# A change to a kernel

A Trainium2 kernel in raw Bass. Each change is traced through the code before it is run; then its result is given, and at the end why.

## The inputs

From the reference program:

~~~python
kernel_name = 'mk_adaln_d2_jaxref_r8_ab4df4'
~~~

The reference program's inputs, by name, type and shape:

~~~text
L0_attn_x: float32 [4, 1024, 128]
L0_attn_Wi: float32 [512, 128]
L0_attn_conv_w: float32 [256, 1, 4]
L0_attn_conv_b: float32 [256]
L0_attn_Wx: float32 [96, 256]
L0_attn_Wdt: float32 [256, 64]
L0_attn_bdt: float32 [256]
L0_attn_A_log: float32 [256, 16]
L0_attn_Dp: float32 [256]
L0_attn_Wo: float32 [128, 256]
L0_ffn_router_w: float32 [8, 128]
L0_ffn_w_gate: float32 [8, 256, 128]
L0_ffn_w_up: float32 [8, 256, 128]
L0_ffn_w_down: float32 [8, 128, 256]
L0_c: float32 [4, 128]
L0_wmod: float32 [128, 768]
L1_attn_W_in: float32 [128, 772]
L1_attn_conv_w: float32 [512, 4]
L1_attn_conv_b: float32 [512]
L1_attn_dt_bias: float32 [4]
L1_attn_A_log: float32 [4]
L1_attn_D: float32 [4]
L1_attn_rms_w: float32 [256]
L1_attn_W_out: float32 [256, 128]
L1_attn_ln_g: float32 [128]
L1_attn_ln_b: float32 [128]
L1_ffn_gate_w: float32 [8, 128]
L1_ffn_gate_b: float32 [8]
L1_ffn_expert_bias: float32 [8]
L1_ffn_w1: float32 [8, 128, 512]
L1_ffn_b1: float32 [8, 512]
L1_ffn_w2: float32 [8, 512, 128]
L1_ffn_b2: float32 [8, 128]
L1_c: float32 [4, 128]
L1_wmod: float32 [128, 768]
~~~

## The kernel

This version passes the check below. Parts that the changes do not touch are left out, as marked.

~~~python
from contextlib import ExitStack
import concourse.bass as bass
from concourse import mybir
ALU = mybir.AluOpType
ACT = mybir.ActivationFunctionType
F32 = mybir.dt.float32
BF16 = mybir.dt.bfloat16
F16 = mybir.dt.float16
AX = mybir.AxisListType.X
P = 128
NBATCH = 4
SEQ = 1024
TOKENS = NBATCH * SEQ
TILES = TOKENS // P
BT = SEQ // P
COL = 512
# ... lines 17 to 26 left out
NE = 8
# ... lines 28 to 31 left out
CHOICES = (2, 1)
WAVES = 2
WAVE_TILES = TILES // WAVES
WAVE_SLOTS = WAVE_TILES + NE - 1
SLOTS = (CHOICES[0] * TILES + NE, WAVES * WAVE_SLOTS)
# ... lines 37 to 43 left out
def mamba(nc, a, m):
    UNITS = 2 * N0
    TOTAL = NBATCH * UNITS
    BS, CS, BUS, HS, DS, XS = 4, 5, 7, 6, 5, 3
    LEAD = 3
# ... lines 49 to 73 left out
    ROWS, STORE_ROWS, LOAD_ROWS, WEIGH_OUT, FIRST_MOD, LAYER1 = 3, 11, 13, 18, 3, 8
# ... lines 75 to 121 left out
    with ExitStack() as ctx:
        sb = lambda name, shape, dt=F32: ctx.enter_context(nc.sbuf_tensor("ma_" + name, shape, dt))
        sem = lambda name: m.kept.enter_context(nc.semaphore("ma_" + name))
# ... lines 125 to 144 left out
        first_x, mod_loaded, taps_loaded, x_loaded, rest_loaded = (
            sem(n) for n in "first_x mod_loaded taps_loaded x_loaded rest_loaded".split())
        mod_done, prep, act_prep, pool_prep, xn_done, rows_moved = (
            sem(n) for n in "mod_done prep act_prep pool_prep xn_done rows_moved".split())
        (piece_done, piece_read, silu_done, z_silu_done, soft_step, ln_done, delta_done, u_done, stored, bu_done,
         decay_done, scan_done, product_done, pool_product_done, acc_done, yg_done, out_done, x_done, wo_done,
         counted, chain, var_log, rstd_done, shift_done, hat_done, logits_done, logits_read, act_carry,
         pool_carry) = (
            sem(n) for n in ("piece_done piece_read silu_done z_silu_done soft_step ln_done delta_done u_done stored "
# ... lines 154 to 156 left out
        loaded_b = [sem(f"loaded_b{i}") for i in range(BS)]
        loaded_c = [sem(f"loaded_c{i}") for i in range(CS)]
# ... lines 159 to 182 left out
        def _(sp):
# ... lines 184 to 198 left out
            def load_c(g):
# ... lines 200 to 205 left out
                sp.dma_start(row_c[g % CS][:], rows[b][2 * n + 1, col(c)].partition_broadcast(P)
                             ).then_inc(loaded_c[g % CS], 16)
# ... lines 208 to 627 left out
        def _(pool):
# ... lines 629 to 639 left out
            def times_c(g):
                n = g % N0
                pool.wait_ge(loaded_c[g % CS], 16 * (g // CS + 1))
# ... lines 643 to 647 left out
                pool.tensor_tensor(hs[:], hs[:], both(row_c[g % CS]), ALU.mult).then_inc(pool_product_done, 1)
# ... lines 649 to 669 left out
            def prepare_small():
                pool.wait_ge(rest_loaded, 16 * 10)
                pool.tensor_scalar(m.count128[:], m.count[:, 0:TILES], float(P), None, ALU.mult).then_inc(pool_prep, 1)
# ... lines 673 to 699 left out
        def _(dve):
# ... lines 701 to 718 left out
            def times_c(g, j):
# ... lines 720 to 725 left out
                dve.wait_ge(loaded_c[g % CS], 16 * (g // CS + 1))
                dve.tensor_tensor(h[g % HS][:, j, :], decay[s % DS][:], row_c[g % CS][:], ALU.mult).then_inc(product_done, 1)
# ... lines 728 to 750 left out
            def settle():
                dve.wait_ge(prep, preps[0])
# ... lines 753 to 820 left out
            for b in range(NBATCH):
                more = b + 1 < NBATCH
                for s in range(UNITS):
# ... lines 824 to 830 left out
                    for c in range(NCOL):
                        of = b - c
# ... lines 833 to 856 left out
def route(nc, a, m, layer):
    choices = CHOICES[layer]
    slots = SLOTS[layer]
# ... lines 860 to 862 left out
    MARK = 8
# ... lines 864 to 866 left out
    with ExitStack() as ctx:
        sb = lambda name, shape, dt=F32: ctx.enter_context(nc.sbuf_tensor(tag + name, shape, dt))
        sem = lambda name: m.kept.enter_context(nc.semaphore(tag + name))
        ahead_ps = ctx.enter_context(nc.psum_tensor(tag + "ahead_ps", [P, TILES * NE], F32))
        total_ps = ctx.enter_context(nc.psum_tensor(tag + "total_ps", [P, TILES * NE], F32))
        R = [P, TILES, NE]
# ... lines 873 to 884 left out
        take_ps = ctx.enter_context(nc.psum_tensor(tag + "take_ps", [P, slots], F32))
# ... lines 886 to 891 left out
        step, chosen_done, counted, marked, taken, split, spot_step = (
# ... lines 893 to 895 left out
        if layer == 0:
# ... lines 897 to 899 left out
            raw_loaded = sem("raw_loaded")
# ... lines 901 to 903 left out
            moment_step, root_step, hat_done, act_hat_done, turned, written, lg_done, back_done, back_read = (
                sem(n) for n in "moment_step root_step hat_done act_hat_done turned written lg_done back_done "
# ... lines 906 to 908 left out
        def _(pe):
            if layer == 0:
                for r in range(2):
# ... lines 912 to 914 left out
                    tr.then_inc(turned, 1)
# ... lines 916 to 941 left out
        def _(act):
            if layer == 0:
# ... lines 944 to 951 left out
                for r in range(2):
                    act.wait_ge(turned, r + 1)
# ... lines 954 to 969 left out
        def _(dve):
            steps = m.route_steps
            def step_of(ins):
                steps[0] += 1
                ins.then_inc(step, 1)
            def settle():
                dve.wait_ge(step, steps[0])
# ... lines 977 to 1021 left out
            ahead = ahead_ps[:].rearrange("p (t e) -> p t e", t=TILES)
# ... lines 1023 to 1038 left out
            where = m.where[:, 0:choices, :]
# ... lines 1040 to 1047 left out
            for k in range(choices):
                for g in range(TILES // MARK):
                    T = slice(g * MARK, (g + 1) * MARK)
                    of = k * (TILES // MARK) + g
                    before = marks + own_marks(of)
                    A, B = [P, MARK, P], [P, MARK, slots]
                    dve.tensor_tensor(in_slot[:, k, T, :], m.counth[:, 0:slots].unsqueeze(1).broadcast_to(B),
                                      slot[:, k, T].unsqueeze(2).broadcast_to(B), ALU.is_equal).then_inc(marked, 1)
                    if of not in by_act:
                        dve.tensor_tensor(at_spot[:, k, T, :], m.counth[:].unsqueeze(1).broadcast_to(A),
                                          spot[:, k, T].unsqueeze(2).broadcast_to(A), ALU.is_equal).then_inc(marked, 1)
# ... lines 1059 to 1094 left out
def sorted_experts(nc, m, layer):
    slots = SLOTS[layer]
    FB = (F0 if layer == 0 else F1) // P
    UP = 2 * F0 if layer == 0 else F1
    width = WIDTH[layer]
    GROUP, READ = 4, 8
    ROWS, AHEAD, WS, HS = 8, 4, 7, 3
    tag = f"s{layer}_"
    with ExitStack() as ctx:
        sb = lambda name, shape, dt=F32: ctx.enter_context(nc.sbuf_tensor(tag + name, shape, dt))
        sem = lambda name: m.sems["so_" + name]
        base = layer * SLOTS[0]
        ps = lambda name: [ctx.enter_context(nc.psum_tensor(f"{tag}{name}{i}", [P, COL], F32)) for i in range(2)]
# ... lines 1108 to 1114 left out
        copied, turned, turn_read, up_done, act_done, ht_done, out_done, out_read = (
            sem(n) for n in "copied turned turn_read up_done act_done ht_done out_done out_read".split())
        fetched = [sem(f"fetched{i}") for i in range(ROWS)]
        stored = [sem(f"stored{i}") for i in range(2)]
        block = ctx.enter_context(nc.Block())
        @block.gpsimd
        def _(pool):
            pool.wait_ge(m.rows_stored, 16 * NBATCH * (layer + 1))
            for s in range(slots):
                if s >= AHEAD:
                    pool.wait_ge(turned, base + s - AHEAD + 1)
                pool.indirect_dma_start(rows[s % ROWS][:], None, m.xs[layer], bass.IndirectOffsetOnAxis(
                    ap=m.take[:, s:s + 1], axis=0)).then_inc(fetched[s % ROWS], 16)
        @block.tensor
        def _(pe):
            def turn(s):
                pe.wait_ge(fetched[s % ROWS], 16 * ((base + s) // ROWS + 1))
                if s >= 2:
                    pe.wait_ge(turn_read, base + s - 1)
                pe.transpose(xt_ps[s % 2][:, 0:P], rows[s % ROWS][:], m.ident[:]).then_inc(turned, 1)
            def widen(s):
                pe.wait_ge(copied, base + s + 1)
                pe.wait_ge(turn_read, base + s + 1)
                if s >= 2:
                    pe.wait_ge(ht_done, base + s - 1)
# ... lines 1140 to 1143 left out
            def narrow(s):
                pe.wait_ge(ht_done, base + s + 1)
                if s >= 2:
                    pe.wait_ge(out_read, base + s - 1)
# ... lines 1148 to 1151 left out
            for i in range(slots + 3):
                if i < slots:
                    turn(i)
                if 1 <= i < slots + 1:
# ... lines 1156 to 1159 left out
        def _(act):
            def read_turned(s):
                act.wait_ge(turned, base + s + 1)
                if s >= 2:
                    act.wait_ge(up_done, base + s - 1)
                act.activation(xt[s % 2][:], xt_ps[s % 2][:, 0:P], ACT.Copy).then_inc(turn_read, 1)
            def activate(s):
                act.wait_ge(up_done, base + s + 1)
                if layer == 0:
                    if s >= 2:
                        act.wait_ge(ht_done, base + s - 1)
                    act.activation(act_g[s % 2][:], up_ps[s % 2][:, 0:F0], ACT.Silu).then_inc(act_done, 1)
                else:
                    if s >= HS:
                        act.wait_ge(out_done, base + s - HS + 1)
# ... lines 1175 to 1178 left out
            for i in range(slots + 1):
                if i < slots:
# ... lines 1181 to 1184 left out
        def _(dve):
            registers = [dve.alloc_register(f"{tag}owner{i}") for i in range(READ)]
            def copy_weights(s):
                if s % READ == 0:
                    dve.load(registers, m.owner[0:1, s:s + READ])
                if s >= WS:
                    dve.wait_ge(out_read, base + s - WS + 1)
                expert = dve.snap(registers[s % READ], min_val=0, max_val=NE - 1)
                dve.tensor_copy(w[s % WS][:], m.w[layer][:, bass.ds(expert, 1), :].rearrange("p o f -> p (o f)")
                                ).then_inc(copied, 1)
            def multiply(s):
                dve.wait_ge(act_done, base + s + 1)
                if s >= HS:
                    dve.wait_ge(out_done, base + s - HS + 1)
                dve.tensor_tensor(ht[s % HS][:], up_ps[s % 2][:, F0:2 * F0], act_g[s % 2][:], ALU.mult
                                  ).then_inc(ht_done, 1)
            def read_out(s):
                g, t = s // GROUP, s % GROUP
                if t == 0 and g >= 2:
                    dve.wait_ge(stored[g % 2], 16 * (base // (2 * GROUP) + g // 2))
                dve.wait_ge(out_done, base + s + 1)
                dst = outs[g % 2][:, t, :]
                if layer == 0:
                    dve.tensor_copy(dst, out_ps[s % 2][:, 0:P]).then_inc(out_read, 1)
                else:
                    dve.wait_ge(copied, base + s + 1)
                    dve.tensor_tensor(dst, out_ps[s % 2][:, 0:P], w[s % WS][:, 2 * F1 + FB:2 * F1 + FB + P], ALU.add
                                      ).then_inc(out_read, 1)
            copy_weights(0)
            copy_weights(1)
            for i in range(slots + 4):
                if layer == 0 and 1 <= i < slots + 1:
# ... lines 1217 to 1219 left out
                if i + 2 < slots:
                    copy_weights(i + 2)
        @block.sync
        def _(sp):
            for g in range(slots // GROUP):
                sp.wait_ge(out_read, base + (g + 1) * GROUP)
                sp.dma_start(m.ys[layer][g * GROUP * P:(g + 1) * GROUP * P, :].rearrange("(q p) d -> p q d", p=P),
                             outs[g % 2][:]).then_inc(stored[g % 2], 16)
            for r in range(2):
                sp.wait_ge(stored[r], 16 * ((base + slots) // (2 * GROUP)))
def middle(nc, a, m):
# ... lines 1231 to 1233 left out
    GROUP, GROUPS, FETCH = 4, 2, 4
    CONV = (2, 3)
    GATHERS = (2, 2, 2, 2, 2, 2, 2, 2)
    FIRST_GATHERS = (0, 0, 2, 2, 3, 3, 3, 3)
    SILU = 6
    CS, AHEAD = 3, 4
# ... lines 1240 to 1246 stand in the diff
        out = []
        if s == 0 and valid(b - 2):
            out += [("n11", b - 2, 0), ("n11", b - 2, 1)]
        if s == 5 and valid(b + 2):
# ... lines 1251 to 1286 left out
    updates = lambda T: T // BT * UPDATES + min(T % BT, UPDATES)
    upfreed = lambda T: T // BT * UPDATES + max(T % BT - 1, 0)
    states = lambda T: T // BT * UPDATES + max(T % BT, 1) - 1
    with ExitStack() as ctx:
        sb = lambda name, shape, dt=F32: ctx.enter_context(nc.sbuf_tensor("mi_" + name, shape, dt))
        two = lambda name, shape: [sb(f"{name}{i}", shape) for i in range(2)]
        sem = lambda name: m.kept.enter_context(nc.semaphore("mi_" + name))
# ... lines 1294 to 1298 left out
        ahead_ps, total_ps = list_ps[:, 0:WAVE_TILES * NE], list_ps[:, P:P + WAVE_TILES * NE]
        take_ps, last_lg_ps = list_ps[:, 2 * P:2 * P + WAVE_SLOTS], list_ps[:, 3 * P:3 * P + BT * NE]
# ... lines 1301 to 1318 left out
        WS, HS, ROWS, AHEAD_ROWS, READ, FB = 7, 3, 8, 4, 8, F1 // P
# ... lines 1320 to 1327 left out
        at_spot = overlay("at_spot", [P, WAVE_TILES, P], F16, at)
        in_slot = overlay("in_slot", [P, WAVE_TILES, WAVE_SLOTS], F16, at + 2 * WAVE_TILES * P)
        at += 2 * WAVE_TILES * P + 1024
        val, upto, spot_place = (overlay(n, [P, WAVE_TILES, NE], F32, at + i * 4 * WAVE_TILES * NE)
                                 for i, n in enumerate(("val", "upto", "spot_place")))
        assert at + 3 * 4 * WAVE_TILES * NE <= nc.sbuf_base
        at = (nc.sbuf_base + 31) // 32 * 32
        raw1 = sb("raw1", [P, PAD + SEQ])
        sum_rows = [overlay(f"sum_rows{i}", [P, GROUP, P], F32, at + i * 4 * COL) for i in range(2)]
        at = (nc.sbuf_base + 31) // 32 * 32
        outs = two("outs", [P, BT, P])
        expert_outs = [overlay(f"expert_outs{i}", [P, GROUP, P], F32, at + i * 4 * COL) for i in range(2)]
        xbc, sz, raw = [xbc0, xbc1], [sz0, sz1], [raw0, raw1]
        sum_rows += two("sum_rows_", [P, GROUP, P])
        rows_in = [sb(f"rows_in{i}", [P, P]) for i in range(ROWS)]
        xt = two("xt", [P, P])
        chosen = sb("chosen", [P, WAVE_TILES, NE], BF16)
        picked, past = sb("picked", [P, WAVE_TILES, NE]), sb("past", [P, NE, WAVE_TILES])
        first, spots, spot_below = (sb(n, [P, WAVE_TILES]) for n in ("first", "spots", "spot_below"))
        used, upto_e, start = (sb(n, [P, NE]) for n in ("used", "upto_e", "start"))
        past_tile, owner = sb("past_tile", [1, WAVE_SLOTS, NE]), sb("owner", [1, WAVE_SLOTS])
        parts = sb("parts", [P, 2, WAVE_TILES], mybir.dt.uint32)
        slot, spot = (sb(n, [P, WAVE_TILES], F16) for n in ("slot", "spot"))
        gm, bt = two("gm", [P, P]), two("bt", [P, P])
        xdt, xdd, S = (two(n, [P, HEADS, HD]) for n in ("xdt", "xdd", "S"))
        yv, yq = two("yv", [P, HALVES, P]), two("yq", [P, HALVES, P])
        DT = [P, BT, HEADS]
        dt, dA, cum, elast, dtl = (two(n, DT) for n in ("dt", "dA", "cum", "elast", "dtl"))
        dtv, dte, lt = (sb(n, DT) for n in ("dtv", "dte", "lt"))
        cs = [sb(f"cs{i}", H4) for i in range(CS)]
        row_sb = sb("row_sb", [BT * HEADS, P])
        rows = [nc.dram_tensor(f"cs_rows{b}", (BT * HEADS, P), F32).ap() for b in range(NBATCH)]
# ... lines 1360 to 1364 left out
        R = [P, TILES, NE]
        keep, below, ex = (c[:].rearrange("p h l -> p (h l)")[:, 0:TILES * NE].rearrange("p (t e) -> p t e", t=TILES) for c in cs)
        total = sb("total", [P, TILES])
        names = ("piece_done piece_read silu_done conv_step combined small hats_done n10_var n10_rstd n10_xn "
                 "ln_var ln_rstd ln_shift ln_applied n11_var n11_rstd n11_xn added "
                 "dt_done dtv_done dt_step soft_done dA_done sums_done cum_done exps_done dtl_done "
                 "g_done gm_done row_read row_stored cdec_done rel_done dec_done tr_done xdt_done xdd_done bt_done cts_done m_done "
                 "st_done s_done y_done yd_done yg_done yq_done sq_done o_done rms_var rms_rstd rms_done lg_done lg_read "
                 "x_done below_done ex_done").split()
        (piece_done, piece_read, silu_done, conv_step, combined, small, hats_done, n10_var, n10_rstd, n10_xn,
         ln_var, ln_rstd, ln_shift, ln_applied, n11_var, n11_rstd, n11_xn, added,
         dt_done, dtv_done, dt_step, soft_done, dA_done, sums_done, cum_done, exps_done, dtl_done,
         g_done, gm_done, row_read, row_stored, cdec_done, rel_done, dec_done, tr_done, xdt_done, xdd_done, bt_done, cts_done, m_done,
         st_done, s_done, y_done, yd_done, yg_done, yq_done, sq_done, o_done, rms_var, rms_rstd, rms_done, lg_done, lg_read,
         x_done, below_done, ex_done) = (sem(n) for n in names)
        cs_loaded = [sem(f"cs_loaded{i}") for i in range(CS)]
        fetched = [sem(f"fetched{i}") for i in range(FETCH)]
        copied, turned, turn_read, up_done, ht_done, out_done, out_read, listed = (
            m.sems["so_" + n] for n in "copied turned turn_read up_done ht_done out_done out_read act_done".split())
        chosen_done, counted, taken, marked = (m.sems["ro_" + n] for n in "chosen_done counted taken split".split())
        before, lists = SLOTS[0], 1
# ... lines 1386 to 1392 stand in the diff
        stores = [(v * WAVE_SLOTS + k, min(v * WAVE_SLOTS + k + GROUP, (v + 1) * WAVE_SLOTS))
                  for v in range(WAVES) for k in range(0, WAVE_SLOTS, GROUP)]
# ... lines 1395 to 1400 stand in the diff
        tiles = lambda b: slice(b * BT, (b + 1) * BT)
        four = lambda t: t.unsqueeze(1).broadcast_to(H4)
        spread = lambda v: v.unsqueeze(2).broadcast_to([P, HEADS, HD])
# ... lines 1404 to 1409 left out
        def _(sp):
            def store_rows(n):
                sp.wait_ge(row_read, n + 1)
                sp.dma_start(rows[n], row_sb[:]).then_inc(row_stored, 16)
            def load_rows(T):
                b, t = divmod(T, BT)
                if t == 0:
                    sp.wait_ge(row_stored, 16 * (b + 1))
                before = T - CS
# ... lines 1419 to 1422 left out
                sp.dma_start(cs[T % CS][:].rearrange("p h l -> p (h l)"),
                             rows[b][t * HEADS:(t + 1) * HEADS, :].rearrange("h l -> (h l)").partition_broadcast(P)
                             ).then_inc(cs_loaded[T % CS], 16)
            def store_normed(n):
                sp.wait_ge(piece_read, read("back11", n, 1))
                v, first_of = divmod(n * SEQ, TOKENS // WAVES)
                sp.dma_start(m.xs_wave[v][first_of:first_of + SEQ, :].rearrange("(t p) d -> p t d", p=P),
                             m.rows[:, tiles(n), :]).then_inc(normed_stored(n), 16)
            def load_experts(i):
                two_of = slice(2 * i, 2 * i + 2)
                sp.wait_ge(yd_done, 2 * (NBATCH - 1) * BT)
# ... lines 1434 to 1445 stand in the diff
                             m.X[:, G * GROUP:(G + 1) * GROUP, :]).then_inc(out_stored, 16)
            store_rows(0)
            for T in range(CS):
                load_rows(T)
            for b in range(NBATCH):
                for s in range(BT):
# ... lines 1452 to 1458 left out
                    if s == 4 and valid(b - 2):
                        store_normed(b - 2)
                    if b == NBATCH - 1 and 2 <= s < 6:
# ... lines 1462 to 1477 stand in the diff
            def gather(n, i):
                G, k, t = n * GROUPS + i // (2 * GROUP), i // GROUP % 2, i % GROUP
                if i % (2 * GROUP) == 0:
                    wait(pool, combined, G - FETCH + 1)
                T = G * GROUP + t
                pool.indirect_dma_start(fetched_rows[G % FETCH][k][:, t, :], None, m.ys[0], bass.IndirectOffsetOnAxis(
                    ap=m.where[:, k, T:T + 1], axis=0)).then_inc(fetched[G % FETCH], 16)
# ... lines 1485 to 1510 left out
            for b in range(NBATCH):
                sent = 0
                for s in range(BT):
# ... lines 1514 to 1518 left out
                    if valid(b + 3):
                        share = FIRST_GATHERS[s] if b == 0 else GATHERS[s]
                        for i in range(sent, sent + share):
                            gather(b + 3, i)
# ... lines 1523 to 1560 stand in the diff
                i = place[key]
                bank = bank_of(key)
                wait(pe, piece_read, i if key in last_keys else i - 1)
                kind, n = key[:2]
# ... lines 1565 to 1598 left out
            def logits(n):
                pe.wait_ge(piece_read, read("n11", n, 1))
                for t in range(BT):
                    bank = lg_ps if n < NBATCH - 1 else last_lg_ps
                    mm = pe.matmul(bank[:, t * NE:(t + 1) * NE], m.hT[:, n, PAD + t * P:PAD + (t + 1) * P], m.gate1[:],
                                   start=True, stop=True)
# ... lines 1605 to 1611 stand in the diff
            def take_rows(v):
                pe.wait_ge(marked, lists + v + 1)
                for t in range(WAVE_TILES):
                    mm = pe.matmul(take_ps, at_spot[:, t, :], in_slot[:, t, :], start=(t == 0), stop=(t == WAVE_TILES - 1))
                mm.then_inc(taken, 1)
            def turn_rows(s):
                pe.wait_ge(row_fetched[s % ROWS], 16 * (rows_before + s // ROWS + 1))
# ... lines 1619 to 1625 left out
                pe.transpose(xt_ps[s % 2][:, 0:P], rows_in[s % ROWS][:], m.ident[:]).then_inc(turned, 1)
# ... lines 1627 to 1635 left out
            def narrow_rows(s):
                pe.wait_ge(ht_done, before + s + 1)
                if s >= 2:
                    pe.wait_ge(out_read, before + s - 1)
# ... lines 1640 to 1648 left out
            def turn(T):
                b, t = divmod(T, BT)
# ... lines 1651 to 1764 left out
        def _(act):
# ... lines 1766 to 1800 left out
            def exps(n):
                act.wait_ge(sums_done, n + 1)
                wait(act, row_stored, 16 * n)
# ... lines 1804 to 1819 left out
            def whole_decay(T):
                act.wait_ge(cs_loaded[T % CS], 16 * (T // CS + 1))
                wait(act, y_done, T - AHEAD + 1)
                act.activation(cdec[T % AHEAD][:], cs[T % CS][:], ACT.Exp).then_inc(cdec_done, 1)
            def spans(T):
                b, t = divmod(T, BT)
                act.wait_ge(cs_loaded[T % CS], 16 * (T // CS + 1))
# ... lines 1827 to 1917 left out
            def read_turned(s):
                act.wait_ge(turned, before + s + 1)
# ... lines 1920 to 1943 left out
        def _(dve):
            steps = [0]
            def step(ins):
                steps[0] += 1
                ins.then_inc(small, 1)
            def settle():
                dve.wait_ge(small, steps[0])
            def combine(n, g):
                G = n * GROUPS + g
                dve.wait_ge(fetched[G % FETCH], 16 * 2 * GROUP * (G // FETCH + 1))
# ... lines 1954 to 2045 left out
            def new_state(T):
# ... lines 2047 to 2053 left out
                else:
                    dve.wait_ge(s_done, updates(T))
                    for h in range(HEADS):
                        ins = dve.scalar_tensor_tensor(new[:, h, :], old[:, h, :], elast[b % 2][:, t, h:h + 1],
# ... lines 2058 to 2071 left out
            def mean_square(G):
                at = G % 2 * GROUP
                dve.wait_ge(sq_done, (G + 1) * GROUP)
                dve.tensor_scalar(rq[G % 2][:], sq_ps[:, at:at + GROUP], 1.0 / D_IN, EPS, ALU.mult, ALU.add).then_inc(rms_var, 1)
            def scale_out(G):
                b, g = divmod(G, GROUPS)
                dve.wait_ge(rms_rstd, G + 1)
                dve.wait_ge(o_done, (G + 1) * GROUP)
                dve.wait_ge(piece_read, read("back10", b, 1))
                for t in range(GROUP):
                    T = G * GROUP + t
                    dve.scalar_tensor_tensor(outs[b % 2][:, g * GROUP + t, :], o_ps[:, t * P:(t + 1) * P], rq[G % 2][:, t:t + 1],
# ... lines 2084 to 2087 left out
            def add_mixed(n):
# ... lines 2089 to 2091 left out
                step(dve.tensor_tensor(o[:], o[:], m.lng_gate[:, n, :].unsqueeze(1).broadcast_to([P, BT, P]), ALU.mult))
                settle()
# ... lines 2094 to 2098 left out
            def then(ins):
                step(ins)
                settle()
            WAVE = [P, WAVE_TILES, NE]
            numbers = m.count[:, 0:NE].unsqueeze(1).broadcast_to(WAVE)
            wave_tiles = lambda v: slice(v * WAVE_TILES, (v + 1) * WAVE_TILES)
            def choose(v):
# ... lines 2106 to 2109 left out
                dve.wait_ge(lg_read, (v + 1) * NBATCH // WAVES)
# ... lines 2111 to 2113 left out
                then(dve.scalar_tensor_tensor(val[:], val[:], float(NE), numbers, ALU.mult, ALU.add))
                then(dve.tensor_reduce(first[:], val[:], AX, ALU.min))
                then(dve.tensor_tensor(onehot, numbers, each(first[:]), ALU.is_equal))
                dve.wait_ge(counted, lists + v)
                dve.tensor_copy(chosen[:], onehot).then_inc(chosen_done, 1)
            def rank(v):
                T = wave_tiles(v)
                total, ahead = (ps.rearrange("p (t e) -> p t e", e=NE) for ps in (total_ps, ahead_ps))
                dve.wait_ge(counted, lists + v + 1)
                for e in range(NE):
                    step(dve.tensor_tensor_scan(upto[:, :, e], m.ones[:, 0:WAVE_TILES], total[:, :, e], 0.0, ALU.mult, ALU.add))
                settle()
                each = [P, NE, WAVE_TILES]
                step(dve.tensor_tensor(past[:], upto[:, WAVE_TILES - 1, :].unsqueeze(2).broadcast_to(each),
                                       m.count128[:, 0:WAVE_TILES].unsqueeze(1).broadcast_to(each), ALU.is_gt))
                step(dve.tensor_tensor(spot_place[:], upto[:], total, ALU.subtract))
                settle()
                step(dve.tensor_reduce(used[:], past[:], AX, ALU.add))
                step(dve.tensor_tensor(spot_place[:], spot_place[:], ahead, ALU.add))
                settle()
                then(dve.tensor_tensor_scan(upto_e[:], m.ones[:, 0:NE], used[:], 0.0, ALU.mult, ALU.add))
                then(dve.tensor_tensor(start[:], upto_e[:], used[:], ALU.subtract))
                then(dve.scalar_tensor_tensor(spot_place[:], start[:].unsqueeze(1).broadcast_to(WAVE), float(P), spot_place[:],
# ... lines 2137 to 2139 left out
            def split(v):
                where = m.where[:, 0, wave_tiles(v)]
                then(dve.tensor_copy(where, spots[:]))
                step(dve.tensor_scalar(parts[:, 0], where, 7, None, ALU.logical_shift_right))
                step(dve.tensor_scalar(parts[:, 1], where, P - 1, None, ALU.bitwise_and))
                settle()
                step(dve.tensor_copy(slot[:], parts[:, 0]))
                step(dve.tensor_copy(spot[:], parts[:, 1]))
                settle()
            def mark(v):
                A, B = [P, WAVE_TILES, P], [P, WAVE_TILES, WAVE_SLOTS]
                dve.wait_ge(taken, lists + v)
                step(dve.tensor_tensor(in_slot[:], m.counth[:, 0:WAVE_SLOTS].unsqueeze(1).broadcast_to(B),
                                       slot[:].unsqueeze(2).broadcast_to(B), ALU.is_equal))
                step(dve.tensor_tensor(at_spot[:], m.counth[:].unsqueeze(1).broadcast_to(A),
                                       spot[:].unsqueeze(2).broadcast_to(A), ALU.is_equal))
                settle()
                dve.tensor_tensor(in_slot[:], in_slot[:], m.ids[:, wave_tiles(v)].unsqueeze(2).broadcast_to(B), ALU.mult
                                  ).then_inc(marked, 1)
            def find_owners(v):
                S = [1, WAVE_SLOTS, NE]
                then(dve.tensor_tensor(past_tile[:], m.count[0:1, 0:WAVE_SLOTS].unsqueeze(2).broadcast_to(S),
                                       upto_e[0:1, :].unsqueeze(1).broadcast_to(S), ALU.is_ge))
                then(dve.tensor_reduce(owner[:], past_tile[:], AX, ALU.add))
                then(dve.tensor_scalar(owner[:], owner[:], float(NE - 1), None, ALU.min))
# ... lines 2165 to 2172 stand in the diff
                if k % READ == 0:
                    size = min(READ, WAVE_SLOTS - k)
                    dve.load(registers[:size], m.owner[0:1, s:s + size])
                if s >= WS:
                    dve.wait_ge(out_read, before + s - WS + 1)
                expert = dve.snap(registers[k % READ], min_val=0, max_val=NE - 1)
                dve.tensor_copy(w[s % WS][:], m.w[1][:, bass.ds(expert, 1), :].rearrange("p o f -> p (o f)")
                                ).then_inc(copied, 1)
# ... lines 2181 to 2187 stand in the diff
                                  w[s % WS][:, 2 * F1 + FB:2 * F1 + FB + P], ALU.add).then_inc(out_read, 1)
# ... lines 2189 to 2195 stand in the diff
                dve.wait_ge(sum_done, 2 * G + 1)
                dve.tensor_tensor(own, own, ys[:], ALU.add).then_inc(sum_done, 1)
            def choice_weight(k):
                over = lambda t: t.unsqueeze(2).broadcast_to(R)
                lg = m.logits[0][:].rearrange("p (t e) -> p t e", t=TILES)
                mx, onehot = m.mx[0][:, k], m.onehot[0][:, 0]
                step(dve.scalar_tensor_tensor(keep, lg, -1.0, lg, ALU.mult, ALU.max))
                step(dve.tensor_tensor(below, over(mx), lg, ALU.subtract))
                settle()
                step(dve.tensor_tensor(keep, keep, over(mx), ALU.max))
                settle()
                step(dve.scalar_tensor_tensor(keep, keep, 2 * JITTER, below, ALU.mult, ALU.is_ge))
                settle()
                dve.tensor_scalar(below, below, -1.0, 0.0, ALU.mult, ALU.min).then_inc(below_done, 1)
                if k == 1:
                    step(dve.scalar_tensor_tensor(keep, onehot, 0.0, keep, ALU.is_equal, ALU.mult))
                    settle()
                dve.wait_ge(ex_done, k + 1)
                step(dve.tensor_tensor(ex, ex, keep, ALU.mult))
                settle()
                step(dve.tensor_reduce(total[:], ex, AX, ALU.add))
                settle()
                step(dve.reciprocal(m.weight[:, k, :], total[:]))
# ... lines 2219 to 2224 stand in the diff
                part = range(c * GROUP, (c + 1) * GROUP)
                combine(0, c)
                dve.wait_ge(combined, c + 1)
                moments(m.X, "n10", n10_var, part)
# ... lines 2229 to 2312 left out
            for i in range(slots + 4):
                if i >= 4:
                    read_out(i - 4)
                if i + 2 < slots:
# ... lines 2317 to 2335 left out
                if i in SUM_AT:
                    add_expert(SUM_AT.index(i))
            for G in range(len(SUM_AT), SUMS):
                add_expert(G)
def build(nc, a, out):
    with ExitStack() as ctx:
        sb = lambda name, shape, dt=F32: ctx.enter_context(nc.sbuf_tensor(name, shape, dt))
# ... lines 2343 to 2353 left out
        m.ids = sb("ids", [P, TILES], F16)
# ... lines 2355 to 2357 left out
            m.onehot.append(sb(f"onehot{layer}", [P, CHOICES[layer], TILES, NE]))
            m.mx.append(sb(f"mx{layer}", [P, CHOICES[layer], TILES]))
        choices_kept(0)
# ... lines 2361 to 2366 stand in the diff
        m.scale = sb("scale", [P, 2, 2, NBATCH])
        m.gate = sb("gate", [P, 2, 2, NBATCH, P])
        m.wc1 = sb("wc1", [P, TAPS, D_IN])
# ... lines 2370 to 2379 left out
        m.lnb_gate = sb("lnb_gate", [P, NBATCH, P])
        m.gate1 = sb("gate1", [P, NE])
        m.gb1 = sb("gb1", [P, 2, NE])
# ... lines 2383 to 2389 stand in the diff
        m.late = ctx.enter_context(nc.semaphore("late"))
        m.rows_stored = ctx.enter_context(nc.semaphore("rows_stored"))
        m.later_loaded = ctx.enter_context(nc.semaphore("later_loaded"))
# ... lines 2393 to 2405 left out
        for name in SORTED_SEMS.split():
            m.sems["so_" + name] = ctx.enter_context(nc.semaphore("so_" + name))
        for name in ROUTE_SEMS.split():
            m.sems["ro_" + name] = ctx.enter_context(nc.semaphore("ro_" + name))
# ... lines 2410 to 2421 left out
def kernel(**inputs):
# ... lines 2423 to 2431 left out
    def experts0():
        gate, up, down = (np.asarray(inputs["L0_ffn_w_" + n]).transpose(0, 2, 1) for n in ("gate", "up", "down"))
        down = down.reshape(NE, F0 // P, P, P).transpose(2, 0, 1, 3).reshape(P, NE, F0)
        return np.ascontiguousarray(np.concatenate([gate.transpose(1, 0, 2), up.transpose(1, 0, 2), down], axis=2))
    def experts1():
        b1 = np.asarray(inputs["L1_ffn_b1"]).reshape(NE, F1 // P, P).transpose(2, 0, 1)
        return np.ascontiguousarray(np.concatenate([by_row("L1_ffn_w1"), by_row("L1_ffn_w2"), b1], axis=2))
    def pairs(v):
        b_and_c = v[RANK:].reshape(2, N0, D_IN).transpose(1, 0, 2).reshape(2 * N0, D_IN)
        return np.concatenate([v[:RANK], b_and_c], axis=0).T
    arrays = {
        "cT": np.ascontiguousarray(np.stack([np.asarray(inputs[f"L{l}_c"]).T for l in range(2)], axis=1)), "L0_wmod": laid("L0_wmod"), "L1_wmod": laid("L1_wmod"),
# ... lines 2444 to 2465 left out
    arrays["ids"] = np.arange(-TOKENS // 2, TOKENS // 2).astype(mybir.dt.np(F16)).reshape(TILES, P).T.copy()
    nc = bacc.Bacc("TRN2", target_bir_lowering=False, num_devices=1)
    aps = {}
    for name, v in arrays.items():
        aps[name] = nc.dram_tensor("in_" + name, v.shape, mybir.dt.from_np(v.dtype), kind="ExternalInput").ap()
    out = nc.dram_tensor("out", (NBATCH, SEQ, P), F32, kind="ExternalOutput").ap()
# ... lines 2472 to 2474 left out
~~~

## The check

Each version is built for the chip and then run in the instruction-level simulator with its race detector on. The run must end, and the outputs must be finite and agree with the reference within bounds. A version can fail by a data race, a semaphore race, a deadlock, NaN or inf, wrong values, a read of memory that it has not written, or a refusal by the build. The simulator fills memory that was never written with NaN and refuses most reads of bytes that still belong to an earlier tile.

## Change 1, to the kernel above

~~~diff
--- before.py
+++ after.py
@@ -1240,7 +1240,8 @@
     FIRST_LIST = (3, 3), (3, 5), (3, 5), (3, 6), (4, 0), (4, 1)
     LAST_NORM = 1, 2, 4, 6, 8
     SECOND_LIST = 9, 10, 11, 12, 13, 14
-    SUM_AT = 36, 42, 48
+    SUM_AT = 34, 37, 40, 43
+    LEAD, SECOND_FROM = 10, 18
     valid = lambda b: 0 <= b < NBATCH
     def pieces(b, s):
         n = b + 1
@@ -1386,7 +1387,6 @@
         row_fetched = [m.sems[f"so_fetched{i}"] for i in range(ROWS)]
         expert_stored = [m.sems[f"so_stored{i}"] for i in range(2)]
         rows_before, stores_before, sums_before = before // ROWS, before // (2 * GROUP), 2 * GROUP * (TILES // GROUP // FETCH)
-        sum_fetched = fetched
         sum_done, out_stored, late_stored = (sem("wave_" + n) for n in "sum_done out_stored late_stored".split())
         normed_stored = lambda n: m.rows_stored if n < NBATCH // 2 else late_stored
         slots = SLOTS[1]
@@ -1395,6 +1395,10 @@
         store_of = [g for g, (lo, hi) in enumerate(stores) for s in range(lo, hi)]
         SUMS = TILES // GROUP
         wave_stores = len(stores) // WAVES
+        size_of = lambda g: stores[g][1] - stores[g][0]
+        put_by = lambda g: 16 * sum(size_of(i) for i in range(g % 2, g + 1, 2))
+        expert_put = [sem(f"expert_put{i}") for i in range(2)]
+        sum_loaded, loads_before = cs_loaded + [row_stored], [len(range(i, TILES, CS)) for i in range(CS)] + [NBATCH]
         block = ctx.enter_context(nc.Block())
         col = lambda c: slice(c * COL, (c + 1) * COL)
         tok = lambda T: slice(T % BT * P, (T % BT + 1) * P)
@@ -1434,12 +1438,17 @@
                 sp.dma_start(m.w[1][:, two_of, 0:WIDTH[1] - P], a["experts1"][:, two_of, :]).then_inc(m.late, 16)
             def load_bias():
                 sp.dma_start(m.w[1][:, :, WIDTH[1] - P:], a["L1_ffn_b2"].partition_broadcast(P)).then_inc(m.late, 16)
-            def store_experts(g):
-                lo, hi = stores[g]
-                sp.wait_ge(out_read, before + hi)
-                v, base = divmod(lo, WAVE_SLOTS)
-                sp.dma_start(m.ys_wave[v][base * P:(base + hi - lo) * P, :].rearrange("(q p) d -> p q d", p=P),
-                             expert_outs[g % 2][:, 0:hi - lo, :]).then_inc(expert_stored[g % 2], 16)
+            def wait_scattered(v):
+                for g in range((v + 1) * wave_stores - 2, (v + 1) * wave_stores):
+                    sp.wait_ge(expert_put[g % 2], put_by(g))
+            def load_sums(G):
+                v, first_of = divmod(G * GROUP * P, TOKENS // WAVES)
+                first_of += v
+                if G >= len(sum_rows):
+                    sp.wait_ge(sum_done, 2 * (G - len(sum_rows) + 1))
+                sp.dma_start(sum_rows[G % len(sum_rows)][:],
+                             m.ys_wave[v][first_of:first_of + GROUP * P, :].rearrange("(t p) d -> p t d", p=P)
+                             ).then_inc(sum_loaded[G % len(sum_rows)], 16)
             def store_sums(G):
                 sp.wait_ge(sum_done, 2 * G + 2)
                 sp.dma_start(m.out[G // 2, G % 2 * COL:(G % 2 + 1) * COL, :].rearrange("(t p) d -> p t d", p=P),
@@ -1462,16 +1471,13 @@
                         load_experts(s - 2)
             load_bias()
             store_normed(NBATCH - 2)
-            for g in range(wave_stores):
-                store_experts(g)
-                if g == 1:
-                    store_normed(NBATCH - 1)
-            for g in range(wave_stores):
-                store_experts(wave_stores + g)
-                if g >= 2:
-                    store_sums(g - 2)
-            for G in range(wave_stores - 2, SUMS):
-                store_sums(G)
+            store_normed(NBATCH - 1)
+            for v in range(WAVES):
+                wait_scattered(v)
+                for G in range(v * SUMS // WAVES, (v + 1) * SUMS // WAVES):
+                    load_sums(G)
+                for G in range(v * SUMS // WAVES, (v + 1) * SUMS // WAVES):
+                    store_sums(G)
             sp.wait_ge(out_stored, 16 * SUMS)
         @block.gpsimd
         def _(pool):
@@ -1523,38 +1529,34 @@
                         sent += share
                     if s == 3 and valid(b):
                         add_bias(b)
-            def fetch_row(s, ahead):
-                if s >= ahead:
-                    pool.wait_ge(turned, before + s - ahead + 1)
+            def fetch_row(s):
+                if s >= ROWS:
+                    pool.wait_ge(turned, before + s - ROWS + 1)
                 pool.indirect_dma_start(rows_in[s % ROWS][:], None, m.xs_wave[s // WAVE_SLOTS], bass.IndirectOffsetOnAxis(
                     ap=m.take[:, s:s + 1], axis=0)).then_inc(row_fetched[s % ROWS], 16)
-            def fetch_sum(t):
-                G = t // GROUP
-                if t % GROUP == 0 and G >= len(sum_rows):
-                    pool.wait_ge(sum_done, 2 * (G - len(sum_rows) + 1))
-                pool.indirect_dma_start(sum_rows[G % len(sum_rows)][:, t % GROUP, :], None, m.ys_wave[t // WAVE_TILES],
-                                        bass.IndirectOffsetOnAxis(ap=m.where[:, 0, t:t + 1], axis=0)
-                                        ).then_inc(sum_fetched[G % len(sum_rows)], 16)
-            def wait_stored(v):
-                for r in range(2):
-                    pool.wait_ge(expert_stored[r], 16 * (stores_before + len(range(r, (v + 1) * wave_stores, 2))))
-            pool.wait_ge(listed, before + 1)
+            def put_rows(s):
+                g = store_of[s]
+                pool.wait_ge(out_read, before + s + 1)
+                pool.indirect_dma_start(m.ys_wave[s // WAVE_SLOTS], bass.IndirectOffsetOnAxis(ap=m.put[:, s:s + 1], axis=0),
+                                        expert_outs[g % 2][:, s - stores[g][0], :], None).then_inc(expert_put[g % 2], 16)
+            pool.wait_ge(listed, before + 2)
             pool.wait_ge(m.rows_stored, 16 * (NBATCH + NBATCH // 2))
+            for s in range(LEAD):
+                fetch_row(s)
             for s in range(WAVE_SLOTS):
-                fetch_row(s, AHEAD_ROWS)
-            pool.wait_ge(listed, before + 2)
-            pool.wait_ge(late_stored, 16 * (NBATCH // 2))
-            rows_first = WAVE_SLOTS + ROWS + 2
-            for s in range(WAVE_SLOTS, rows_first):
-                fetch_row(s, ROWS)
-            wait_stored(0)
-            for t in range(WAVE_TILES):
-                if rows_first + t < slots:
-                    fetch_row(rows_first + t, ROWS)
-                fetch_sum(t)
-            wait_stored(1)
-            for t in range(WAVE_TILES, TILES):
-                fetch_sum(t)
+                if s + LEAD < WAVE_SLOTS:
+                    fetch_row(s + LEAD)
+                if s == SECOND_FROM:
+                    pool.wait_ge(listed, before + 4)
+                    pool.wait_ge(late_stored, 16 * (NBATCH // 2))
+                if s >= SECOND_FROM:
+                    fetch_row(WAVE_SLOTS + 2 * (s - SECOND_FROM))
+                    fetch_row(WAVE_SLOTS + 2 * (s - SECOND_FROM) + 1)
+                put_rows(s)
+            for s in range(WAVE_SLOTS, slots):
+                if s + LEAD < slots:
+                    fetch_row(s + LEAD)
+                put_rows(s)
         @block.tensor
         def _(pe):
             def piece(key):
@@ -1605,7 +1607,7 @@
                 mm.then_inc(lg_done, 1)
             def count_ranks(v):
                 pe.wait_ge(chosen_done, lists + v + 1)
-                pe.wait_ge(listed, before + v)
+                pe.wait_ge(listed, before + 2 * v)
                 flat = chosen[:].rearrange("p t e -> p (t e)")
                 pe.matmul(ahead_ps, m.beforeb[:], flat, start=True, stop=True)
                 pe.matmul(total_ps, m.onesb[:], flat, start=True, stop=True).then_inc(counted, 1)
@@ -2165,8 +2167,13 @@
                 then(dve.tensor_copy(m.owner[:, v * WAVE_SLOTS:(v + 1) * WAVE_SLOTS], owner[:]))
             def list_rows(v):
                 dve.wait_ge(taken, lists + v + 1)
-                dve.tensor_scalar(m.take[:, v * WAVE_SLOTS:(v + 1) * WAVE_SLOTS], take_ps, float(TOKENS // 2 * (1 - v)), float(TOKENS // 2 - 1),
-                                  ALU.add, ALU.min).then_inc(listed, 1)
+                of = slice(v * WAVE_SLOTS, (v + 1) * WAVE_SLOTS)
+                if v == 0:
+                    dve.tensor_scalar(m.take[:, of], take_ps, float(TOKENS // 2), float(TOKENS // 2 - 1), ALU.add, ALU.min
+                                      ).then_inc(listed, 1)
+                else:
+                    dve.tensor_scalar(m.take[:, of], take_ps, -1.0, 0.0, ALU.add, ALU.max).then_inc(listed, 1)
+                dve.tensor_scalar(m.put[:, of], take_ps, float(TOKENS // 2 * (1 - v)), None, ALU.add).then_inc(listed, 1)
             registers = [dve.alloc_register(f"wave_owner{i}") for i in range(READ)]
             def copy_weights(s):
                 v, k = divmod(s, WAVE_SLOTS)
@@ -2181,7 +2188,7 @@
             def read_out(s):
                 g = store_of[s]
                 if s == stores[g][0] and g >= 2:
-                    dve.wait_ge(expert_stored[g % 2], 16 * (stores_before + g // 2))
+                    dve.wait_ge(expert_put[g % 2], put_by(g - 2))
                 dve.wait_ge(out_done, before + s + 1)
                 dve.wait_ge(copied, before + s + 1)
                 dve.tensor_tensor(expert_outs[g % 2][:, s - stores[g][0], :], out_ps[s % 2][:, 0:P],
@@ -2189,7 +2196,7 @@
             def add_expert(G):
                 r = G % len(sum_rows)
                 ys = sum_rows[r]
-                dve.wait_ge(sum_fetched[r], 16 * (sums_before + GROUP * (G // len(sum_rows) + 1)))
+                dve.wait_ge(sum_loaded[r], 16 * (loads_before[r] + G // len(sum_rows) + 1))
                 dve.tensor_tensor(ys[:], ys[:], m.gate[:, 1, 1, G // 2, :].unsqueeze(1).broadcast_to([P, GROUP, P]), ALU.mult
                                   ).then_inc(sum_done, 1)
                 own = m.X[:, G * GROUP:(G + 1) * GROUP, :]
@@ -2219,6 +2226,7 @@
                 settle()
             for q in range(2):
                 step(dve.memset(raw[q][:, 0:PAD], 0.0))
+            step(dve.tensor_scalar(m.ids[:, WAVE_TILES:], m.ids[:, WAVE_TILES:], 1.0, None, ALU.add))
             for k in range(CHOICES[0]):
                 choice_weight(k)
             for c in range(NCOL):
@@ -2361,6 +2369,7 @@
         m.count128 = sb("count128", [P, TILES])
         m.where = sb("where", [P, 2, TILES], mybir.dt.uint32)
         m.take = sb("take", [P, max(SLOTS)], mybir.dt.uint32)
+        m.put = sb("put", [P, SLOTS[1]], mybir.dt.uint32)
         m.weight = sb("weight", [P, 2, TILES])
         m.owner = sb("owner", [1, max(SLOTS)], mybir.dt.int32)
         m.shift = sb("shift", [P, 2, 2, NBATCH])
@@ -2383,7 +2392,7 @@
         m.xs = [nc.dram_tensor("xs0", (TOKENS, P), F32).ap()]
         m.ys = [nc.dram_tensor("ys0", (SLOTS[0] * P, P), F32).ap()]
         m.xs_wave = [nc.dram_tensor(f"xs1_{v}", (TOKENS // WAVES, P), F32).ap() for v in range(WAVES)]
-        m.ys_wave = [nc.dram_tensor(f"ys1_{v}", (WAVE_SLOTS * P, P), F32).ap() for v in range(WAVES)]
+        m.ys_wave = [nc.dram_tensor(f"ys1_{v}", (TOKENS // WAVES + 1, P), F32).ap() for v in range(WAVES)]
         m.mod_rows = nc.dram_tensor("mod_rows", (NBATCH, 14, P), F32).ap()
         m.out = out
         m.kept = ctx
~~~

### Trace

1. Hunks in order.
 - Constants: `SUM_AT` gets four entries; `LEAD = 10`, `SECOND_FROM = 18`.
 - `sum_fetched` alias goes. `put_by`, `expert_put[0..1]`, `sum_loaded` (`cs_loaded` plus `row_stored`) and `loads_before` arrive.
 - SP: `store_experts` goes; `wait_scattered` and `load_sums` arrive; the tail order changes.
 - Pool: `fetch_sum` and `wait_stored` go; `put_rows` scatters `expert_outs` to `m.ys_wave` by `m.put`.
 - PE: `count_ranks` waits `before + 2 * v`.
 - DVE: `list_rows` increments `listed` twice per wave; `read_out` and `add_expert` change waits; `m.ids[:, WAVE_TILES:]` gains 1.
 - Build: `m.put` (46 uint32, 184 bytes per partition); `ys_wave` has 2049 rows.

2. Constants: TILES 32, WAVE_TILES 16, WAVE_SLOTS 23, slots 46, before 72. Each wave has six groups, of sizes 4,4,4,4,4,3. SUMS is 8, and `sum_rows` holds two overlays and two buffers, so 4.

3. Indices. Are empty spots separate from token 0? Wave 0 ids are -2048..-1, empty gives 0. Put is value + 2048: tokens 0..2047, empty 2048, the last of 2049 rows. Take is clamped to 2047. Wave 1 ids become 1..2048, all exact in F16. Take is value - 1 with max 0, giving 0..2047; put is the value plus 0, so tokens land in 1..2048 and empties in 0. `first_of += v` starts the wave 1 loads at row 1. G=4 reads rows 1..512; G=7 reads 1537..2048. G=3 reads 1536..2047 of wave 0. Dummy rows are never loaded, and every loaded row has one token written to it. This closes on `first_of += v`.

4. Who else sees the altered ids? The added `tensor_scalar` is in the DVE body of `middle`, once, ahead of both waves, and counted by `step`; later `settle()` calls cover it before `mark(1)`. Wave 0 uses columns 0..15 only. Layer 0 routing takes place in `route`, a separate function; its use of ids is left out, but it precedes middle, whose gathers consume its `m.where`.

5. Operands. `list_rows` writes uint32 SBUF from one PSUM input on DVE, which is allowed. The scatter has `out, out_offset, in_, None`, issued from Pool, the engine for indirect DMA. Source and destination are both F32, one 128-element row per partition. `m.put` is written before the second increment of each wave.

6. `listed`. Starts at 72; wave 0 gives 74, wave 1 gives 76. Pool waits 74 before row 0 and 76 at s=18. `count_ranks(0)` waits 72, `count_ranks(1)` waits 74, so both reads of `take_ps` are over before `count_ranks(1)` rewrites the list bank. All increments come from one in-order DVE queue. It closes.

7. Fetch coverage. Prologue: rows 0..9. s=0..12: rows 10..22. s=18..22: pairs 23..32. s=23..35: rows 33..45. No row is missed and none is out of order. Row s waits `turned` 72+s-7, meaning row s-8 has left its buffer. `row_fetched` begins at 9*16 per buffer; row 8 gives 16*11, as PE waits. Closed.

8. Can Pool deadlock against PE? Before put 0, row 9 needs row 1 turned, which needs nothing from puts. At s=12, row 22 needs row 14 turned. At s=22, row 32 needs row 24 turned, before put 22. Row 24 itself was issued at s=18. Turning it needs `turn_read`, and the PE pipeline before it has earlier widens and narrows, the narrows up to about slot 20 or 21, needing `out_read` of slots 18 or 19. `read_out(20)` opens g=5 and waits for puts 12..15, already issued. `read_out(23)` opens g=6 and waits for puts 16..19, also issued. At s=23, row 33 needs row 25 turned, which needs `out_read` only up to slot 19, again several slots ahead of any group still unput. Exact positions of some PE calls are left out; the printed loop `slots + 4` with `read_out(i - 4)` gives the same distance. No cycle.

9. Wave 1 list against s=18. `SECOND_LIST` ends at i=14, when DVE has read out slot 10. Through put 17 Pool needs nothing of wave 1. `late_stored` needs `store_normed(2)` and `(3)`; SP now issues both before any scatter wait, and the `LAST_NORM` work ends at i=11. Closed.

10. `expert_put`. Parity 0 has groups 0,2,4: `put_by(4)` = 16*12 = 192. Parity 1: `put_by(5)` = 16*11 = 176. The final values are 384 and 352. Can a later put help fill a wait? Group g+2 on the same parity needs `read_out` of its first slot, which has waited for `put_by(g)`. Each total is therefore every increment that can have been issued, and each completion is counted in full. The Trainium skill's DMA page warns that two DMAs sharing a semaphore can make an intermediate count misleading; these waits are never intermediate. Reuse of `expert_outs` closes on `dve.wait_ge(expert_put[g % 2], put_by(g - 2))`.

11. `sum_loaded`. T=0..31 over three buffers gives 11, 11, 10 loads; `row_stored` has 4. G=0 waits 16*12, G=2 waits 16*11, G=3 waits 16*5; G=7 waits 16*6. All are incremented by SP DMAs. Can new increments meet an old wait for decay rows? `load_sums(0)` follows `wait_scattered(0)`, which follows put 22 and hence DVE, PE and ACT work of the expert phase, after those engines' scan phase. Old waits peak at 176, 176, 160. No mixture arises.

12. Sums and SP. `add_expert(0)` at i=34 needs put 22; slot 30 is already read out by then. G=0..3 fill four distinct buffers, then `store_sums(0..3)` waits through `sum_done` 8, reached at i=43. Loads 4..7 wait 2,4,6,8 and then reuse those buffers. Adds 4..7 follow the DVE loop, so the final puts do not wait on them. SP ends by awaiting all eight output stores. The overlays on `raw1` are reached only after the whole scan. Closed.

13. DRAM overlap. Token destinations are unique, and `wait_scattered(v)` counts every put of the wave before a load. Dummy rows differ: each wave has 23*128 - 2048 = 896 empty spots, hence more than one slot writes row 2048 or row 0, and `put_rows` waits only for `out_read`. The DMA page says that issue order on one queue does not order writes and that a repeated index keeps one writer. Contents are unspecified but finite, and step 3 shows that nobody reads them. It cannot alter an output. It is still an unordered write pair; whether the detector resolves runtime scatter addresses cannot be read from the code.

14. Removed waits. `stores_before` and `sums_before` are unused definitions. No remaining wait printed names `expert_stored` or layer 1 increments of `fetched`. Two semaphores are added, while the sum loads reuse four; the total cannot be formed. The 184-byte growth is small.

15. Weighing: indices, counts, buffer reuse and progress all close. The riskiest new access is the scatter into `ys_wave`, whose useful rows are closed by `sp.wait_ge(expert_put[g % 2], put_by(g))`. The remaining risk is a reported race on the write-only dummy row, with the semaphore total behind it. The forecast is a pass, with B as the main alternative.

Verdict before the run: it passes the check (chance of passing: 66 in 100).

### Result

The version failed with a data race.

~~~text
RaceCondition: Single-core race (core 0)
WRITE(ys1_0) without proper synchronization with prior op WRITE(ys1_0) that updates mi_expert_put0 to 48, but this WRITE only waited on mi_expert_put0 >= 0. Both are SDMA packets (numbered per (queue, engine) ring, over the whole run, in the order their producers registered them): prior is packets on SWDGE queue 0 (qPoolDynamic) engines 4,5,6,7,8,9,10,11,12,13,14,15 (#151 on engine 0); current is packets on SWDGE queue 0 (qPoolDynamic) engines 11,12,13,14,15 (#155 on engine 0): the two DMAs spray these bytes over their engines differently (or the simulator does not know which engine moves whic [cut]
Prior Instruction I-9281 :  PL DMACopy out=[dt.float32@ys1_0_set:[[128, 2049], [1, 128]]] in=[dt.float32@mi_expert_outs0_8709_set+256:[[512, 128], [1, 128]], dt.uint32@put_set+2:[[46, 128], [1, 1]], R[Pool_last_index_9279]] queue=qPoolDynamic mode=Copy oob_is_err=True cce_op=AluOpType.bypass single_packet=False ant_dge_precooked=False  update:S[mi_expert_put0]+=16
Current Instruction I-9297 :  PL DMACopy out=[dt.float32@ys1_0_set:[[128, 2049], [1, 128]]] in=[dt.float32@mi_expert_outs1_8710_set:[[512, 128], [1, 128]], dt.uint32@put_set+4:[[46, 128], [1, 1]], R[Pool_last_index_9295]] queue=qPoolDynamic mode=Copy oob_is_err=True cce_op=AluOpType.bypass single_packet=False ant_dge_precooked=False  update:S[mi_expert_put1]+=16
~~~

## Trying a fix

Step 13 found it: the unordered pair is `put_rows(2)` (`put_set+2`, `mi_expert_put0` at 48) against `put_rows(4)` (`put_set+4`, `mi_expert_outs1`), meeting in `ys1_0` at row 2048. The message is cut after the engine lists. Separate rows per empty spot cure both waves without serializing scatters.

~~~diff
--- before.py
+++ after.py
@@ -2174,5 +2174,10 @@
                 else:
                     dve.tensor_scalar(m.take[:, of], take_ps, -1.0, 0.0, ALU.add, ALU.max).then_inc(listed, 1)
-                dve.tensor_scalar(m.put[:, of], take_ps, float(TOKENS // 2 * (1 - v)), None, ALU.add).then_inc(listed, 1)
+                spare = past[:].rearrange("p e t -> p (e t)")[:, 0:WAVE_SLOTS]
+                then(dve.tensor_scalar(spare, m.ids[:, 0:WAVE_SLOTS], float(TOKENS // 2 * (1 + v) + v), None, ALU.add))
+                then(dve.scalar_tensor_tensor(spare, take_ps, 0.0, spare, ALU.is_equal, ALU.mult))
+                then(dve.tensor_tensor(spare, take_ps, spare, ALU.add))
+                dve.tensor_scalar(m.put[:, of], spare, float(TOKENS // 2 * (1 - v)), None, ALU.add).then_inc(listed, 1)
+                dve.wait_ge(listed, before + 2 * v + 2)
             registers = [dve.alloc_register(f"wave_owner{i}") for i in range(READ)]
             def copy_weights(s):
@@ -2393,5 +2398,5 @@
         m.ys = [nc.dram_tensor("ys0", (SLOTS[0] * P, P), F32).ap()]
         m.xs_wave = [nc.dram_tensor(f"xs1_{v}", (TOKENS // WAVES, P), F32).ap() for v in range(WAVES)]
-        m.ys_wave = [nc.dram_tensor(f"ys1_{v}", (TOKENS // WAVES + 1, P), F32).ap() for v in range(WAVES)]
+        m.ys_wave = [nc.dram_tensor(f"ys1_{v}", (TOKENS // WAVES + (WAVE_SLOTS + 1) * P, P), F32).ap() for v in range(WAVES)]
         m.mod_rows = nc.dram_tensor("mod_rows", (NBATCH, 14, P), F32).ap()
         m.out = out
~~~

The first 23 columns of `m.ids` are distinct, from -2048 to 896, so empty spots get rows 2048 to 4992 in wave 0 and 2049 to 4993 in wave 1, within 5120. Token rows and `listed` counts stay. `past` serves as scratch, so SBUF does not grow. Risks are a left-out use of `past`, and a semaphore race or wrong sum in the reordered tail that the first stop hid. A pass is more likely than not. Chance of passing: 70 in 100.

The patched version passed the check.

The run confirms that separate rows remove the race and that the tail it hid passes; the patched version was not run on a chip. It cures the fault and leaves the scatters unordered among themselves. It gives up DRAM, 5120 rows against 2049 per wave, and holds DVE at each list. That `past` is free there rests partly on left-out lines. The closing `listed` wait and the wave 1 rows were not tested alone.

## Why change 1 failed

The Trainium skill's DMA page gives the rule: the same engine or queue does not order the writes of two DMAs; a wait on the first one's completion semaphore does. The check applies it to dead values too. The message names only the tensor `ys1_0`; that the writes meet in row 2048 follows from the value 0 of an empty spot plus 2048 in `m.put`, and from the pass of the patch that changes only the rows of empty spots. Before the change, `store_experts` wrote a separate block of rows per group, so no two stores met.

On a chip the failing version should do no harm (not run): `load_sums` never reads row 2048 of wave 0 or row 0 of wave 1.

The trace in hindsight. Step 13 reached the fault and then discounted it. It wrote that "more than one slot writes row 2048 or row 0" and that `put_rows` waits only for `out_read`, but weighed it by "It cannot alter an output". The check fails on a data race whether or not the bytes are read later.

Its doubt whether the detector resolves runtime scatter addresses was also given too much weight. If it did not, and took the whole tensor, the token scatters of one wave would overlap too and the race would still be reported. Either reading of the detector pointed to a race; only a detector blind to indirect writes would let it pass. The patched version passes with scatters just as unordered, which bears out that actual rows are compared.

Step 3 had closed the indices on token rows and loaded rows, without asking whether two slots share a dummy row. Step 15 then ranked a write pair with no order as a remaining risk. The counts in steps 7, 8, 10, 11 and 12 recount correctly.

To carry over. When a scatter sends padding entries to one shared dummy row, treat that row as a destination of every DMA that has padding. A completion wait between those DMAs cures this, and so does a dummy row of its own for each DMA, even if nobody reads it; the DMA page also wants the indices unique within one DMA. The patch gives each entry its own row, which meets both.
